# A change to a kernel

A Trainium2 kernel in raw Bass. Each change is traced through the code before it is run; then its result is given, and at the end why.

## The inputs

From the reference program:

~~~python
kernel_name = 'mk_adaln_attn_ffn_d1_seqx_r8_47e517'
~~~

The reference program's inputs, by name, type and shape:

~~~text
x: float32 [4, 256, 256]
fside_BxSxS_0: float32 [4, 256, 256]
cond_512: float32 [4, 64]
L0_cond_w: float32 [256]
L0_cond_u: float32 [256]
L0_attn_W_K: float32 [16, 128, 256]
L0_attn_W_Q: float32 [16, 128, 256]
L0_attn_W_V: float32 [16, 128, 256]
L0_attn_W_O: float32 [256, 2048]
L0_cond2_w: float32 [256]
L0_cond2_u: float32 [256]
L0_ffn_gate_w: float32 [8, 256]
L0_ffn_expert_w: float32 [8, 256, 256]
L0_ffn_expert_b: float32 [8, 256]
~~~

## The kernel

This version passes the check below. Parts that the changes do not touch are left out, as marked.

~~~python
import concourse.bass as bass
import concourse.mybir as mybir
from concourse.alu_op_type import AluOpType as ALU
ACT = mybir.ActivationFunctionType
AX = mybir.AxisListType
F32, F32R, F16 = mybir.dt.float32, mybir.dt.float32r, mybir.dt.float16
BF16, U32 = mybir.dt.bfloat16, mybir.dt.uint32
P = 128
B, T, C = 4, 256, 256
TD = 64
H, DH = 16, 128
E = 8
CB = C // P
N = B * T
PAIR = 2 * T
NPAIR = B // 2
GROUPS, GH = 4, 4
HEADS = NPAIR * GH
TB = PAIR // P
SLOT = CB * GH * DH
SLOT_Q, SLOT_K, SLOT_V, SLOT_O = range(4)
EXPERT_SLOTS = (SLOT_V, SLOT_Q, SLOT_K, SLOT_O)
SCALE = float(DH) ** -0.5
MASKED = -1e10
LIFT = 2.0 ** 15
PROJ_AHEAD = TB + 2
PROJ_GROUP = HEADS * 2 + NPAIR * TB
UNITS_GROUP = HEADS * 2
ZO_GROUP = HEADS + NPAIR * CB
COND1_DVE, COND1_ACT, COND1_POOL = 16, 4, 5
GATE_STEPS = 3 + 4 * TB
COND2_DVE, COND2_ACT, COND2_POOL = 17, 3, 5
def head_plan(group):
    proj, zo = 0, (1 + CB if group == "first" else 0)
    steps = []
    for p in range(NPAIR):
        for h in range(GH):
            last_pair = group == "last" and p == NPAIR - 1
            step = {"p": p, "h": h, "hd": p * GH + h}
            step["next_qk"] = not (last_pair and h == GH - 1)
            if step["next_qk"]:
                step["q"] = proj
                proj += 1
                step["k"] = proj
                proj += 1
            step["v"] = []
            chunks = ([[], [], [0, 1], [2, 3]] if group == "first" else [[0], [], [1], [2, 3]]) if p == 0 else [[], [], [0, 1], [2, 3]]
            if not last_pair:
                for t in chunks[h]:
                    step["v"].append((t, proj))
                    proj += 1
            step["o"] = []
            if h == 1 and not (group == "first" and p == 0):
                for c in range(CB):
                    step["o"].append((c, zo))
                    zo += 1
            step["prev"] = not (group == "first" and p == 0 and h == 0)
            step["prev_h"], step["prev_p"] = (h - 1) % GH, p if h else 1 - p
            step["prev_units"] = [2 * step["hd"] - 2, 2 * step["hd"] - 1] if step["prev"] else []
            step["z"] = zo
            zo += step["prev"]
            steps.append(step)
    return steps
FIRST, MIDDLE, LAST = head_plan("first"), head_plan("middle"), head_plan("last")
PROJ_TOTAL = PROJ_AHEAD + PROJ_GROUP * (GROUPS - 1) + max(s["k"] for s in LAST if s["next_qk"]) + 1
def zo_base(g):
    return ZO_GROUP * g - 1 - CB
ZO_UNITS = zo_base(GROUPS)
ZO_TOTAL = ZO_UNITS + 1
ZO_X0 = zo_base(GROUPS - 1) + LAST[GH + 1]["o"][-1][1] + 1
def proj_base(g):
    return PROJ_GROUP * g + PROJ_AHEAD
def proj_bank(i):
    return i % 3
def zo_bank(i):
    return (i + zo_base(0)) % 2
def last_event(plan, p, kind):
    return max(e for s in plan if s["p"] == p for _, e in s[kind])
def build(nc, ctx, ap):
    def sb(name, shape, dt):
        return ctx.enter_context(nc.sbuf_tensor(name, shape, dt))
    def sem(name):
        return ctx.enter_context(nc.semaphore(name))
# ... lines 84 to 108 left out
    qk_hi = sb("qk_hi", [P, 2, 2, PAIR], F32R)
# ... lines 110 to 116 left out
    rsum = sb("rsum", [P, 2, 2], F32)
    prob = sb("prob", [P, 2, 3 * P], F32)
    prob16 = sb("prob16", [P, 2, 2, 3 * P], F16)
    pT = sb("pT", [P, 2, 2, 4 * P], F32R)
# ... lines 121 to 133 left out
    def ps(name, dt=F32):
        return ctx.enter_context(nc.psum_tensor(name, [P, 512 if dt == F32 else 1024], dt))
# ... lines 136 to 144 left out
    consts = sem("consts")
    const_step = sem("const_step")
    pre_dve, pre_act = sem("pre_dve"), sem("pre_act")
    c1_dve, c1_act, c1_pool = ([sem(f"c1_{n}{k}") for k in range(2)] for n in ("dve", "act", "pool"))
    c2_dve, c2_act, c2_pool = sem("c2_dve"), sem("c2_act"), sem("c2_pool")
    yhi_done, ylo_done = sem("yhi_done"), sem("ylo_done")
# ... lines 151 to 154 left out
    summed, recipd, halved_hi, halved = sem("summed"), sem("recipd"), sem("halved_hi"), sem("halved")
# ... lines 156 to 163 left out
    def _(sp):
        sp.dma_start(wu[:], ap["wu"]).then_inc(in_small, 16)
        sp.dma_start(temb[:], ap["temb"].partition_broadcast(P)).then_inc(in_small, 16)
        sp.dma_start(fT[:, :, 0:PAIR], ap["fT"][:, :, 0:PAIR]).then_inc(in_f0, 16)
        sp.dma_start(xT[:, :, 0:PAIR], ap["xT"][:, :, 0:PAIR]).then_inc(in_x0, 16)
        def load(g):
            if g:
                sp.wait_ge(wlo_v, g)
            sp.dma_start(raw[:, SLOT_V], ap["weights"][g, :, SLOT_V]).then_inc(raw_v, 16)
            if g:
                sp.wait_ge(wlo_qk, g * GH)
            sp.dma_start(raw[:, SLOT_Q:SLOT_K + 1], ap["weights"][g, :, SLOT_Q:SLOT_K + 1]).then_inc(raw_qk, 16)
            if g:
                sp.wait_ge(wlo_o, g)
            sp.dma_start(raw[:, SLOT_O], ap["weights"][g, :, SLOT_O]).then_inc(raw_o, 16)
        load(0)
        sp.dma_start(fT[:, :, PAIR:N], ap["fT"][:, :, PAIR:N]).then_inc(in_f1, 16)
        sp.dma_start(xT[:, :, PAIR:N], ap["xT"][:, :, PAIR:N]).then_inc(in_x1, 16)
        sp.dma_start(gate_w[:], ap["gate_w"]).then_inc(in_late, 16)
        sp.dma_start(expert_b[:], ap["expert_b"]).then_inc(in_late, 16)
        for g in range(1, GROUPS + 1):
            load(g)
        for k in range(NPAIR * TB):
            sp.wait_ge(expert_read, (k // TB) * 4 * TB + 3 * TB + k % TB + 1)
            sp.dma_start(ap["out"][k * P:(k + 1) * P, :], acc[:, k, :]).then_inc(stored, 16)
        sp.wait_ge(stored, 16 * NPAIR * TB)
    EK, EUK, EKV, DF, DB, NF, NB = range(7)
    VCOPY = tiles[:, 1, 6]
    def keys(b):
        return fT[:, :, bass.ds(b * T, T)] if not isinstance(b, int) else fT[:, :, b * T:(b + 1) * T]
    def cols(t, b):
        return t[:, :, bass.ds(b * T, T)] if not isinstance(b, int) else t[:, :, b * T:(b + 1) * T]
    def col(t, b):
        return t[:, bass.ds(b, 1)] if not isinstance(b, int) else t[:, b:b + 1]
    def dec(w, c, b):
        d = decay[:, w, c]
        return (d[:, bass.ds(b, 1)] if not isinstance(b, int) else d[:, b:b + 1]).to_broadcast([P, T])
    def steps_of(b, w):
        if w == 0:
            k = b % 2
            n = b // 2
            return (lambda i: tiles[:, k, i]), (c1_dve[k], c1_act[k], c1_pool[k]), (n * COND1_DVE, n * COND1_ACT, n * COND1_POOL)
        return (lambda i: tiles[:, 0, i]), (c2_dve, c2_act, c2_pool), (b * COND2_DVE, b * COND2_ACT, b * COND2_POOL)
    def cond_dve(dve, b, w):
        tile, (done, act, pool), (d0, a0, p0) = steps_of(b, w)
        f = keys(b)
        if w == 0 and b >= 2:
            dve.wait_ge(done, d0)
            dve.wait_ge(act, a0)
            dve.wait_ge(pool, p0)
            dve.wait_ge(yhi_done, b - 1)
            dve.wait_ge(ylo_done, b - 1)
        if w == 1:
            dve.wait_ge(c1_dve[0], 2 * COND1_DVE)
            dve.wait_ge(c1_dve[1], 2 * COND1_DVE)
            dve.wait_ge(yhi_done, B)
            dve.wait_ge(ylo_done, B)
            if not isinstance(b, int) or b > 0:
                dve.wait_ge(done, d0)
                dve.wait_ge(pool, p0)
        if w == 0:
            dve.wait_ge(in_f0 if b < 2 else in_f1, 16)
        dve.tensor_scalar(tile(EK), f, 30.0, None, ALU.min).then_inc(done, 1)
        for c in range(CB):
            dve.tensor_scalar(tile(EUK)[:, c], f[:, c], wu[:, 2 * w + 1, c:c + 1], 30.0, ALU.add, ALU.min).then_inc(done, 1)
        yield
        dve.wait_ge(act, a0 + 1)
        for c in range(CB):
            dve.tensor_tensor_scan(tile(DF)[:, c], dec(w, c, b), tile(EK)[:, c], 0.0, ALU.mult, ALU.add).then_inc(done, 1)
        for c in range(CB):
            dve.tensor_tensor_scan(tile(DB)[:, c][:, ::-1], dec(w, c, b), tile(EK)[:, c][:, ::-1], 0.0, ALU.mult, ALU.add).then_inc(done, 1)
        yield
        dve.wait_ge(pool, p0 + 1)
        for c in range(CB):
            dve.tensor_tensor_scan(tile(NF)[:, c], dec(w, c, b), tile(EKV)[:, c], 0.0, ALU.mult, ALU.add).then_inc(done, 1)
        for c in range(CB):
            dve.tensor_tensor_scan(tile(NB)[:, c][:, ::-1], dec(w, c, b), tile(EKV)[:, c][:, ::-1], 0.0, ALU.mult, ALU.add).then_inc(done, 1)
        yield
        dve.wait_ge(done, d0 + 7)
        dve.tensor_tensor(tile(DF), tile(DF), tile(DB), ALU.add).then_inc(done, 1)
        dve.wait_ge(pool, p0 + 2)
        dve.wait_ge(done, d0 + 12)
        dve.tensor_tensor(tile(DF), tile(DF), tile(EUK), ALU.add).then_inc(done, 1)
        yield
        if w == 0:
            dve.wait_ge(act, a0 + 4)
            dve.wait_ge(done, d0 + 13)
            dve.scalar_tensor_tensor(tile(DF), tile(DF), 1e-8, tile(EK), ALU.max, ALU.mult).then_inc(done, 1)
            dve.wait_ge(done, d0 + 14)
            dve.reciprocal(tile(DB), tile(DF)).then_inc(done, 1)
            yield
            dve.wait_ge(done, d0 + 15)
            dve.wait_ge(pool, p0 + 5)
            dve.scalar_tensor_tensor(tile(NB), tile(NF), col(tout, b), tile(DB), ALU.mult, ALU.mult).then_inc(done, 1)
            yield
        else:
            dve.wait_ge(done, d0 + 13)
            dve.tensor_scalar(tile(DF), tile(DF), 1e-8, None, ALU.max).then_inc(done, 1)
            dve.wait_ge(done, d0 + 14)
            dve.reciprocal(tile(DB)[:, 0], tile(DF)[:, 0]).then_inc(done, 1)
            yield
            dve.reciprocal(tile(DB)[:, 1], tile(DF)[:, 1]).then_inc(done, 1)
            yield
            dve.wait_ge(pool, p0 + 5)
            dve.wait_ge(done, d0 + 16)
            dve.scalar_tensor_tensor(cols(ratio2, b), tile(NF), col(tout, b), tile(DB), ALU.mult, ALU.mult).then_inc(done, 1)
            yield
    def cond_act(act, b, w):
        tile, (dve, done, pool), (d0, a0, p0) = steps_of(b, w)
        act.wait_ge(dve, d0 + 1)
        act.activation(tile(EK), tile(EK), ACT.Exp).then_inc(done, 1)
        if w == 1:
            act.activation(VCOPY, keys(b), ACT.Copy).then_inc(done, 1)
        act.wait_ge(dve, d0 + 3)
        act.activation(tile(EUK), tile(EUK), ACT.Exp).then_inc(done, 1)
        yield
        if w == 0:
            act.wait_ge(in_x0 if b < 2 else in_x1, 16)
            act.wait_ge(dve, d0 + 7)
            act.wait_ge(pool, p0 + 2)
            act.activation(tile(EK), cols(xT, b), ACT.Exp, scale=-1.0).then_inc(done, 1)
            act.wait_ge(done, a0 + 3)
            act.activation(tile(EK), tile(EK), ACT.Copy, bias=1.0).then_inc(done, 1)
            yield
            act.wait_ge(dve, d0 + COND1_DVE)
            act.activation(cols(y_hi, b), tile(NB), ACT.Copy).then_inc(yhi_done, 1)
            yield
    def cond_pool(pool, b, w):
        tile, (dve, act, done), (d0, a0, p0) = steps_of(b, w)
        f = keys(b) if w == 0 else VCOPY
        if w == 1:
            pool.wait_ge(act, a0 + 2)
        pool.wait_ge(act, a0 + 1)
        pool.tensor_tensor(tile(EKV), tile(EK), f, ALU.mult).then_inc(done, 1)
        pool.wait_ge(act, a0 + 2 + w)
        pool.tensor_tensor(tile(EUK), tile(EUK), tile(EK), ALU.subtract).then_inc(done, 1)
        yield
        pool.wait_ge(dve, d0 + 11)
        pool.tensor_tensor(tile(NF), tile(NF), tile(NB), ALU.add).then_inc(done, 1)
        pool.wait_ge(done, p0 + 2)
        pool.tensor_tensor(tile(EKV), tile(EUK), f, ALU.mult).then_inc(done, 1)
        pool.wait_ge(done, p0 + 4)
        pool.tensor_tensor(tile(NF), tile(NF), tile(EKV), ALU.add).then_inc(done, 1)
        yield
        if w == 0:
            pool.wait_ge(yhi_done, b + 1)
            pool.tensor_tensor(cols(y_lo, b), tile(NB), cols(y_hi, b).bitcast(F32), ALU.subtract).then_inc(ylo_done, 1)
            yield
    def weights_of(kind, h=None):
        if kind == "qk":
            return lambda t: t[:, SLOT_Q:SLOT_K + 1, :, h * DH:(h + 1) * DH]
        return lambda t: t[:, SLOT_V if kind == "v" else SLOT_O]
    ROWS = ((slice(0, P), 0), (slice(P, 3 * P), 1))
    @block.gpsimd
    def _(pool):
        pool.memset(identf[:], 0.0).then_inc(const_step, 1)
        pool.memset(ident16[:], 0.0).then_inc(const_step, 1)
        pool.memset(identb[:], 0.0).then_inc(const_step, 1)
        pool.memset(negmask[:], 0.0).then_inc(const_step, 1)
        pool.wait_ge(const_step, 4)
        for m in (identf, ident16, identb):
            pool.affine_select(out=m[:], in_=m[:], compare_op=ALU.not_equal, fill=1.0, base=0,
                               pattern=[[-1, P]], channel_multiplier=1).then_inc(consts, 1)
        pool.affine_select(out=negmask[:], in_=negmask[:], compare_op=ALU.is_ge, fill=MASKED, base=0,
                           pattern=[[-1, P]], channel_multiplier=1).then_inc(consts, 1)
        for e in range(E):
            pool.memset(iota[:, e:e + 1], float(e)).then_inc(consts, 1)
        def refill(kind, g, h=None):
            view = weights_of(kind, h)
            hi, lo = {"v": (whi_v, wlo_v), "qk": (whi_qk, wlo_qk), "o": (whi_o, wlo_o)}[kind]
            pool.wait_ge(hi, (g * GH + h if kind == "qk" else g) + 1)
            pool.tensor_tensor(view(w_lo), view(raw), view(w_hi).bitcast(F32), ALU.subtract).then_inc(lo, 1)
        c = [cond_pool(pool, b, 0) for b in range(B)]
        next(c[0])
        next(c[1])
        refill("v", 0)
        next(c[0])
        next(c[0])
        next(c[1])
        refill("qk", 0, 0)
        next(c[1])
        for h in range(1, GH):
            refill("qk", 0, h)
        def group(g):
            if isinstance(g, int) and g == 0:
                for b in (2, 3, 2, 2, 3, 3):
                    next(c[b])
            else:
                for _ in cond_pool(pool, g, 1):
                    pass
            refill("o", g)
            refill("v", g + 1)
            refill("qk", g + 1, 0)
            refill("qk", g + 1, 1)
            if isinstance(g, int) and g == 0:
                for _ in cond_pool(pool, 0, 1):
                    pass
            refill("qk", g + 1, 2)
            refill("qk", g + 1, 3)
        group(0)
        with pool.Fori(1, GROUPS) as g:
            group(g)
        refill("o", GROUPS)
    @block.scalar
    def _(act):
        act.wait_ge(in_small, 32)
        act.activation(ew[:], wu[:, 0:4:2], ACT.Exp).then_inc(pre_act, 1)
        act.wait_ge(pre_act, 1)
        act.activation(ew[:], ew[:], ACT.Exp, scale=-1.0).then_inc(pre_act, 1)
        act.wait_ge(pre_dve, 1)
        act.activation(tf[:], tsum[:], ACT.Exp, scale=-1.0).then_inc(pre_act, 1)
        def refill(kind, g, h=None, freed=None):
            view = weights_of(kind, h)
            landed, hi = {"v": (raw_v, whi_v), "qk": (raw_qk, whi_qk), "o": (raw_o, whi_o)}[kind]
            act.wait_ge(landed, g * 16 + 16)
            if freed is not None:
                act.wait_ge(*freed)
            act.activation(view(w_hi), view(raw), ACT.Copy).then_inc(hi, 1)
        def high_part(g, hd, k):
            if k == 0:
                act.wait_ge(recipd, g * HEADS + hd + 1)
            if not (isinstance(g, int) and g == 0 and hd == 0):
                act.wait_ge(transposed, g * UNITS_GROUP + 2 * hd + k - 1)
            for c, q in ROWS:
                act.activation(prob16[:, k, 0, c], prob[:, k, c], ACT.Copy, scale=rsum[:, k, q:q + 1]).then_inc(halved_hi, 1)
        def project_hi(out, i, bank):
            act.wait_ge(projected, i + 1)
            act.activation(out, psA[bank][:], ACT.Copy).then_inc(proj_hi, 1)
        c = [cond_act(act, b, 0) for b in range(B)]
        next(c[0])
        next(c[1])
        refill("v", 0)
        next(c[0])
        refill("qk", 0, 0)
        next(c[1])
        for h in range(1, GH):
            refill("qk", 0, h)
        next(c[0])
        refill("o", 0)
        next(c[1])
        for t in range(TB):
            project_hi(v_hi[:, 0, t], t, proj_bank(t))
        for j in range(2):
            project_hi(qk_hi[:, 0, j], TB + j, proj_bank(TB + j))
        def transposed_copy(g, k):
            act.wait_ge(transposed, g * UNITS_GROUP + k + 1)
            act.activation(pT[:, k % 2, :, P:4 * P], psT[:, 0:6 * P].rearrange("p (a n) -> p a n", a=2),
                           ACT.Copy).then_inc(pT_ready, 1)
        def z_high(h, i, bank):
            act.wait_ge(zo_done, i + 1)
            act.activation(z_hi[:, h], psZ[bank][:], ACT.Copy, scale=1.0 / LIFT).then_inc(z_hi_done, 1)
        def group(g, plan, extra):
            for s in plan:
                hd, par = s["hd"], (s["hd"] + 1) % 2
                if s["prev"]:
                    transposed_copy(g, s["prev_units"][0])
                act.wait_ge(ntopped, g * HEADS + hd + 1)
                for k in (0, 1):
                    act.activation(prob[:, k, 0:P], psS[k][:, 0:P], ACT.Exp, scale=SCALE,
                                   bias=ntop[:, k, 0:1], accum_out=ssum[:, k, 0:1])
                    act.activation(prob[:, k, P:3 * P], psS[k][:, 2 * P:4 * P], ACT.Exp, scale=SCALE,
                                   bias=ntop[:, k, 1:2], accum_out=ssum[:, k, 1:2]).then_inc(exped, 1)
                if s["next_qk"]:
                    project_hi(qk_hi[:, par, 0], proj_base(g) + s["q"], proj_bank(s["q"]))
                if s["prev"]:
                    transposed_copy(g, s["prev_units"][1])
                if s["next_qk"]:
                    project_hi(qk_hi[:, par, 1], proj_base(g) + s["k"], proj_bank(s["k"]))
                high_part(g, hd, 0)
                high_part(g, hd, 1)
                for f in extra.get((s["p"], s["h"], "a"), ()):
                    f()
                def z():
                    if s["prev"]:
                        z_high(s["prev_h"], zo_base(g) + s["z"], zo_bank(s["z"]))
                if s["h"] == 0:
                    z()
                for t, i in s["v"]:
                    project_hi(v_hi[:, 1 - s["p"], t], proj_base(g) + i, proj_bank(i))
                if s["h"]:
                    z()
                for f in extra.get((s["p"], s["h"], "c"), ()):
                    f()
        def extras(g, plan):
            first = isinstance(g, int) and g == 0
            c2 = cond_act(act, g, 1)
            out = {
                (1, 0, "a"): [lambda: refill("v", g + 1, freed=(projected, proj_base(g) + last_event(plan, 0, "v") + 1))],
                (1, 0, "c"): [lambda: refill("qk", g + 1, 0, (projected, proj_base(g) + plan[3]["k"] + 1))],
                (1, 1, "a"): [lambda: refill("qk", g + 1, 1, (projected, proj_base(g) + plan[4]["k"] + 1))],
                (1, 2, "a"): [lambda: refill("qk", g + 1, 2, (projected, proj_base(g) + plan[5]["k"] + 1))],
                (1, 3, "a"): [lambda: refill("qk", g + 1, 3, (projected, proj_base(g) + plan[6]["k"] + 1))],
            }
            if first:
                out[(0, 0, "a")] = [lambda: next(c[2]), lambda: next(c[3])]
                out[(0, 0, "c")] = [lambda: next(c[2])]
                out[(0, 1, "a")] = [lambda: next(c[3])]
                out[(0, 1, "c")] = [lambda: next(c[2])]
                out[(0, 2, "c")] = [lambda: next(c[3])]
                out[(1, 1, "c")] = [lambda: next(c2)]
            else:
                out[(0, 0, "c")] = [lambda: next(c2)]
                out[(0, 2, "a")] = [lambda: refill("o", g, freed=(zo_done, zo_base(g) + MIDDLE[1]["o"][-1][1] + 1))]
            if plan is LAST:
                out[(1, 1, "c")] = [lambda: y2_sigmoid(0), lambda: y2_sigmoid(1)]
                out[(1, 2, "c")] = [lambda: y2_hi(0), lambda: y2_hi(1)]
            return out
        def y2_sigmoid(b):
            act.wait_ge(zo_read, ZO_X0 if b < 2 else ZO_TOTAL + CB)
            act.activation(cols(y2, b), cols(xT, b), ACT.Sigmoid).then_inc(sigmoid2, 1)
        def y2_hi(b):
            act.wait_ge(y2_done, b + 1)
            act.wait_ge(projected, proj_base(GROUPS - 1) + LAST[2]["k"] + 1 if b < 2 else PROJ_TOTAL)
            act.activation(cols(y_hi, b), cols(y2, b), ACT.Copy).then_inc(y2hi_done, 1)
        group(0, FIRST, extras(0, FIRST))
        with act.Fori(1, GROUPS - 1) as g:
            group(g, MIDDLE, extras(g, MIDDLE))
        group(GROUPS - 1, LAST, extras(GROUPS - 1, LAST))
        for k in (-2, -1):
            transposed_copy(GROUPS, k)
        def gate_softmax(p):
            act.wait_ge(gate_step, p * GATE_STEPS + 2 + 2 * TB)
            act.activation(gw2[:], gap[:], ACT.Sigmoid).then_inc(gate_soft, 1)
            act.activation(gw1[:], gap[:], ACT.Sigmoid, scale=-1.0).then_inc(gate_soft, 1)
        def copies(p):
            act.wait_ge(gT_done, p + 1)
            act.activation(gatesT[:, p], psG[0:E, :], ACT.Copy).then_inc(gT_copied, 1)
            for k in range(2):
                act.wait_ge(based, 2 * p + k + 1)
                act.activation(acc[:, p * TB + 2 * k:p * TB + 2 * k + 2],
                               psB[k][:].rearrange("p (a n) -> p a n", a=2), ACT.Copy).then_inc(base_copied, 1)
        gate_softmax(0)
        z_high(GH - 1, ZO_UNITS, zo_bank(ZO_GROUP))
        copies(0)
        for b in range(2, 4):
            y2_sigmoid(b)
        refill("o", GROUPS, freed=(zo_done, ZO_TOTAL + CB))
        for b in range(2, 4):
            y2_hi(b)
        gate_softmax(1)
        copies(1)
    @block.vector
    def _(dve):
        dve.wait_ge(in_small, 32)
        dve.tensor_reduce(tsum[:], temb[:], AX.X, ALU.add).then_inc(pre_dve, 1)
        dve.wait_ge(pre_act, 3)
        dve.tensor_scalar(tf[:], tf[:], 1.0, None, ALU.add).then_inc(pre_dve, 1)
        dve.wait_ge(pre_dve, 2)
        dve.reciprocal(tf[:], tf[:]).then_inc(pre_dve, 1)
        dve.wait_ge(pre_dve, 3)
        dve.tensor_scalar(tdec[:], tf[:], 0.5, 0.5, ALU.mult, ALU.add).then_inc(pre_dve, 1)
        dve.tensor_scalar(tout[:], tf[:], 0.2, 0.8, ALU.mult, ALU.add).then_inc(pre_dve, 1)
        dve.wait_ge(pre_dve, 5)
        for w in range(2):
            for c in range(CB):
                dve.tensor_scalar(decay[:, w, c], tdec[:], ew[:, w, c:c + 1], None, ALU.mult).then_inc(pre_dve, 1)
        dve.memset(pT[:, :, :, 0:P].bitcast(F32), 0.0).then_inc(pre_dve, 1)
        dve.wait_ge(pre_dve, 10)
        def project_lo(out, hi, i, bank):
            dve.wait_ge(proj_hi, i + 1)
            dve.tensor_tensor(out, psA[bank][:], hi.bitcast(F32), ALU.subtract).then_inc(proj_lo, 1)
        c = [cond_dve(dve, b, 0) for b in range(B)]
        for b in (0, 1, 0, 1, 0, 0, 0, 1, 0, 1, 1, 1):
            next(c[b])
        for t in range(TB):
            project_lo(v_lo[:, 0, t], v_hi[:, 0, t], t, proj_bank(t))
        for j in range(2):
            project_lo(qk_lo[:, 0, j], qk_hi[:, 0, j], TB + j, proj_bank(TB + j))
        def maxima(g, hd):
            for k in (0, 1):
                dve.wait_ge(scored, g * UNITS_GROUP + 2 * hd + k + 1)
                dve.tensor_reduce(top[:, k, 0:1], psS[k][:, 0:P], AX.X, ALU.max).then_inc(topped, 1)
                dve.tensor_reduce(top[:, k, 1:2], psS[k][:, 2 * P:4 * P], AX.X, ALU.max).then_inc(topped, 1)
            dve.wait_ge(topped, 4 * (g * HEADS + hd + 1))
            dve.tensor_scalar(ntop[:], top[:], -SCALE, None, ALU.mult).then_inc(ntopped, 1)
        def sums(g, hd):
            dve.wait_ge(exped, 2 * (g * HEADS + hd + 1))
            dve.tensor_scalar(ssmall[:], ssum[:], 1.0 / LIFT, None, ALU.mult).then_inc(summed, 1)
        def reciprocals(g, hd):
            dve.wait_ge(summed, g * HEADS + hd + 1)
            dve.reciprocal(rsum[:], ssmall[:]).then_inc(recipd, 1)
        def low_part(g, hd, k):
            dve.wait_ge(halved_hi, 2 * (g * UNITS_GROUP + 2 * hd + k) + 2)
            for c, q in ROWS:
                dve.scalar_tensor_tensor(prob16[:, k, 1, c], prob[:, k, c], rsum[:, k, q:q + 1], prob16[:, k, 0, c],
                                         ALU.mult, ALU.subtract).then_inc(halved, 1)
        def add_output(p, c, i, bank):
            dve.wait_ge(zo_done, i + 1)
            dve.wait_ge(zo_read, i)
            x = xT[:, c, p * PAIR:(p + 1) * PAIR]
            dve.tensor_tensor(x, psZ[bank][:], x, ALU.add).then_inc(zo_read, 1)
        def z_low(h, n, bank):
            dve.wait_ge(z_hi_done, n)
            dve.scalar_tensor_tensor(z_lo[:, h], psZ[bank][:], 1.0 / LIFT, z_hi[:, h].bitcast(F32),
                                     ALU.mult, ALU.subtract).then_inc(zo_read, 1)
        def group(g, plan, extra):
            for s in plan:
                hd, par = s["hd"], (s["hd"] + 1) % 2
                maxima(g, hd)
                if hd > 1:
                    z_low((hd - 2) % GH, g * HEADS + hd - 1, zo_bank(plan[hd - 1]["z"]))
                elif not (isinstance(g, int) and g == 0):
                    z_low((hd - 2) % GH, g * HEADS + hd - 1, zo_bank(plan[hd - 1]["z"] if hd else -1))
                if s["next_qk"]:
                    project_lo(qk_lo[:, par, 0], qk_hi[:, par, 0], proj_base(g) + s["q"], proj_bank(s["q"]))
                sums(g, hd)
                if s["next_qk"]:
                    project_lo(qk_lo[:, par, 1], qk_hi[:, par, 1], proj_base(g) + s["k"], proj_bank(s["k"]))
                reciprocals(g, hd)
                low_part(g, hd, 0)
                low_part(g, hd, 1)
                outputs = [lambda c=c, i=i: add_output(1 - s["p"], c, zo_base(g) + i, zo_bank(i)) for c, i in s["o"]]
                for f in outputs[:1] + extra.get((s["p"], s["h"], "a"), []) + outputs[1:]:
                    f()
                for t, i in s["v"]:
                    project_lo(v_lo[:, 1 - s["p"], t], v_hi[:, 1 - s["p"], t], proj_base(g) + i, proj_bank(i))
                for f in extra.get((s["p"], s["h"], "c"), ()):
                    f()
        def extras(g, plan):
            c2 = cond_dve(dve, g, 1)
            n2 = lambda: next(c2)
            if isinstance(g, int) and g == 0:
                n0, n1 = lambda: next(c[2]), lambda: next(c[3])
                out = {(0, 0, "a"): [n0, n1], (0, 0, "c"): [n0, n0, n0], (0, 1, "a"): [n1, n0], (0, 1, "c"): [n0, n1],
                       (0, 2, "a"): [n1, n1], (0, 2, "c"): [n1],
                       (1, 1, "a"): [n2], (1, 1, "c"): [n2], (1, 2, "a"): [n2], (1, 2, "c"): [n2],
                       (1, 3, "a"): [n2], (1, 3, "c"): [n2, n2]}
            else:
                out = {(0, 0, "a"): [n2], (0, 1, "a"): [n2, n2], (0, 1, "c"): [n2], (1, 1, "a"): [n2, n2], (1, 1, "c"): [n2]}
            if plan is LAST:
                out[(1, 2, "a")] = [lambda: y2_product(0), lambda: y2_product(1)]
                out[(1, 3, "a")] = [lambda: y2_lo(0), lambda: y2_lo(1)]
            return out
        def y2_product(b):
            dve.wait_ge(sigmoid2, b + 1)
            dve.wait_ge(c2_dve, (b + 1) * COND2_DVE)
            dve.tensor_tensor(cols(y2, b), cols(y2, b), cols(ratio2, b), ALU.mult).then_inc(y2_done, 1)
        def y2_lo(b):
            dve.wait_ge(y2hi_done, b + 1)
            dve.tensor_tensor(cols(y_lo, b), cols(y2, b), cols(y_hi, b).bitcast(F32), ALU.subtract).then_inc(y2lo_done, 1)
        group(0, FIRST, extras(0, FIRST))
        with dve.Fori(1, GROUPS - 1) as g:
            group(g, MIDDLE, extras(g, MIDDLE))
        group(GROUPS - 1, LAST, extras(GROUPS - 1, LAST))
        z_low(GH - 2, GROUPS * HEADS - 1, zo_bank(-1))
        def gate(p):
            n = [p * GATE_STEPS]
            def step(ins):
                n[0] += 1
                ins.then_inc(gate_step, 1)
# ... lines 614 to 633 left out
        def add_experts(j):
# ... lines 635 to 640 left out
            for e in range(2):
                if e:
                    dve.wait_ge(expert_half, j + 1)
                ins = dve.scalar_tensor_tensor(a, psE[j % 4][:, e * C:(e + 1) * C], gates[:, p, t, 2 * slot + e:2 * slot + e + 1],
                                               a, ALU.mult, ALU.add)
                ins.then_inc(expert_read if e else expert_half, 1)
        gate(0)
        z_low(GH - 1, GROUPS * HEADS, zo_bank(ZO_GROUP))
# ... lines 649 to 656 left out
    def _(pe):
        def three(out, pairs, start=True, stop=True):
            n = len(pairs)
            for k, ((ah, al), (bh, bl)) in enumerate(pairs):
                pe.matmul(out, ah, bh, start=start and k == 0, stop=False)
                pe.matmul(out, ah, bl, start=False, stop=False)
                ins = pe.matmul(out, al, bh, start=False, stop=stop and k == n - 1)
            return ins
        def both(hi, lo, *index):
            return hi[index], lo[index]
        def bank_free(i):
            if not (isinstance(i, int) and i < 3):
                pe.wait_ge(proj_lo, i - 2)
        def project_qk(j, h, p, i, bank):
            bank_free(i)
            three(psA[bank][:], [(both(w_hi, w_lo, slice(None), SLOT_Q + j, c, slice(h * DH, (h + 1) * DH)),
                                  both(y_hi, y_lo, slice(None), c, slice(p * PAIR, (p + 1) * PAIR)))
                                 for c in range(CB)]).then_inc(projected, 1)
        def project_v(t, p, i, bank):
            bank_free(i)
            k = p * PAIR + t * P
            three(psA[bank][:], [(both(y_hi, y_lo, slice(None), c, slice(k, k + P)),
                                  both(w_hi, w_lo, slice(None), SLOT_V, c)) for c in range(CB)]).then_inc(projected, 1)
        def scores(g, k, par):
            b = k % 2
            if not (isinstance(g, int) and g * UNITS_GROUP + k < 2):
                pe.wait_ge(exped, g * UNITS_GROUP + k - 1)
            for q in range(2):
                out, tokens = psS[b][:, q * T:(q + 1) * T], slice(b * T + q * P, b * T + q * P + P)
                keys_hi, keys_lo = (t[:, par, 1, b * T:(b + 1) * T] for t in (qk_hi, qk_lo))
                pe.matmul(out, qk_hi[:, par, 0, tokens], keys_hi, start=True, stop=False)
                pe.matmul(out, qk_hi[:, par, 0, tokens], keys_lo, start=False, stop=False)
                pe.matmul(out[:, q * P:(q + 1) * P], identb[:], negmask[:], start=False, stop=False)
                ins = pe.matmul(out, qk_lo[:, par, 0, tokens], keys_hi, start=False, stop=True)
            ins.then_inc(scored, 1)
        def transposes(g, k):
            u = k % 2
            pe.wait_ge(halved, 2 * (g * UNITS_GROUP + k + 1))
            if not (isinstance(g, int) and g * UNITS_GROUP + k < 1):
                pe.wait_ge(pT_ready, g * UNITS_GROUP + k)
            for part in range(2):
                for n, c in enumerate((2, 0, 1)):
                    o = (part * 3 + n) * P
                    ins = pe.transpose(psT[:, o:o + P], prob16[:, u, part, c * P:(c + 1) * P], ident16[:])
            ins.then_inc(transposed, 1)
        def zo_free(i):
            if not (isinstance(i, int) and i < 2):
                pe.wait_ge(zo_read, i - 1)
        def values(n, h, p, i, bank):
            zo_free(i)
            for b in range(2):
                pe.wait_ge(pT_ready, n + b + 1)
                ins = three(psZ[bank][:, b * T:(b + 1) * T],
                            [(both(v_hi, v_lo, slice(None), p, 2 * b + kb, slice(h * DH, (h + 1) * DH)),
                              (pT[:, b, 0, (1 - kb) * T:(2 - kb) * T], pT[:, b, 1, (1 - kb) * T:(2 - kb) * T]))
                             for kb in range(2)])
            ins.then_inc(zo_done, 1)
        def output(c, i, bank):
            zo_free(i)
            pe.wait_ge(zo_read, i - c)
            three(psZ[bank][:], [(both(w_o_hi, w_o_lo, slice(None), h, slice(c * P, (c + 1) * P)),
                                  both(z_hi, z_lo, slice(None), h)) for h in range(GH)]).then_inc(zo_done, 1)
        w_o_hi = w_hi[:, SLOT_O].rearrange("p c n -> p (c n)").rearrange("p (h n) -> p h n", h=GH)
        w_o_lo = w_lo[:, SLOT_O].rearrange("p c n -> p (c n)").rearrange("p (h n) -> p h n", h=GH)
        pe.wait_ge(yhi_done, 2)
        pe.wait_ge(ylo_done, 2)
        pe.wait_ge(wlo_v, 1)
        for t in range(TB):
            project_v(t, 0, t, proj_bank(t))
        pe.wait_ge(wlo_qk, 1)
        for j in range(2):
            project_qk(j, 0, 0, TB + j, proj_bank(TB + j))
        pe.wait_ge(consts, 4 + E)
        pe.wait_ge(pre_dve, 10)
        def group(g, plan):
            for s in plan:
                p, h, par = s["p"], s["h"], s["hd"] % 2
                units = [2 * s["hd"], 2 * s["hd"] + 1]
                if s["hd"]:
                    pe.wait_ge(proj_lo, proj_base(g) + plan[s["hd"] - 1]["k"] + 1)
                elif isinstance(g, int) and g == 0:
                    pe.wait_ge(proj_lo, PROJ_AHEAD)
                else:
                    pe.wait_ge(proj_lo, proj_base(g) - PROJ_GROUP + MIDDLE[-1]["k"] + 1)
                for k in units:
                    scores(g, k, par)
                if s["prev"]:
                    transposes(g, s["prev_units"][0])
                nh, np_ = (h + 1) % GH, (p if h < GH - 1 else 1 - p)
                ng = g if s["hd"] < HEADS - 1 else g + 1
                if s["next_qk"]:
                    pe.wait_ge(wlo_qk, ng * GH + nh + 1)
                    if isinstance(g, int) and g == 0 and p == 0 and h == GH - 1:
                        pe.wait_ge(yhi_done, 4)
                        pe.wait_ge(ylo_done, 4)
                    project_qk(0, nh, np_, proj_base(g) + s["q"], proj_bank(s["q"]))
                if s["prev"]:
                    transposes(g, s["prev_units"][1])
                if not s["next_qk"]:
                    logits(0)
                if s["next_qk"]:
                    project_qk(1, nh, np_, proj_base(g) + s["k"], proj_bank(s["k"]))
                for c, i in s["o"]:
                    pe.wait_ge(wlo_o, g + (1 if p == 1 else 0))
                    output(c, zo_base(g) + i, zo_bank(i))
                def z():
                    if s["prev"]:
                        values(g * UNITS_GROUP + s["prev_units"][0], s["prev_h"], s["prev_p"],
                               zo_base(g) + s["z"], zo_bank(s["z"]))
                if h == 0:
                    z()
                for t, i in s["v"]:
                    if isinstance(g, int) and g == 0 and p == 0:
                        pe.wait_ge(yhi_done, 3 + t // 2)
                        pe.wait_ge(ylo_done, 3 + t // 2)
                    pe.wait_ge(wlo_v, g + 1 + p)
                    project_v(t, 1 - p, proj_base(g) + i, proj_bank(i))
                if h:
                    z()
        def logits(p):
            pe.wait_ge(in_late, 32)
            pe.wait_ge(y2_done, 2 * p + 2)
            if p == 0:
                pe.wait_ge(proj_lo, PROJ_TOTAL)
            else:
                pe.wait_ge(gT_copied, p)
            for t in range(TB):
                for c in range(CB):
                    n = p * PAIR + t * P
                    ins = pe.matmul(psG[:, t * E:(t + 1) * E], y2[:, c, n:n + P], gate_w[:, c], start=c == 0, stop=c == CB - 1)
            ins.then_inc(logits_done, 1)
        def gates_turn(p):
            pe.wait_ge(gates_done, p + 1)
            if p:
                pe.wait_ge(gT_copied, p)
            for t in range(TB):
                ins = pe.transpose(psG[0:E, t * P:(t + 1) * P], gates[:, p, t], identf[:])
            ins.then_inc(gT_done, 1)
        def base(p):
            pe.wait_ge(gT_copied, p + 1)
            if p == 0:
                pe.wait_ge(exped, GROUPS * UNITS_GROUP)
            else:
                pe.wait_ge(base_copied, 2 * p)
# ... lines 801 to 809 left out
        def experts(j):
# ... lines 811 to 817 left out
            if j < 4 * TB:
                if slot == 0:
                    pe.wait_ge(wlo_v, GROUPS + 1)
                elif slot < 3:
                    pe.wait_ge(wlo_qk, (GROUPS + 1) * GH)
                else:
                    pe.wait_ge(wlo_o, GROUPS + 1)
            pe.wait_ge(y2lo_done, 2 * p + t // 2 + 1)
            n = p * PAIR + t * P
            three(psE[j % 4][:], [(both(y_hi, y_lo, slice(None), c, slice(n, n + P)),
                                both(w_hi, w_lo, slice(None), EXPERT_SLOTS[slot], c)) for c in range(CB)]).then_inc(expert_done, 1)
        group(0, FIRST)
        with pe.Fori(1, GROUPS - 1) as g:
# ... lines 831 to 838 left out
        base(0)
        pe.wait_ge(wlo_o, GROUPS)
        for c in range(CB):
            output(c, ZO_TOTAL + c, zo_bank(ZO_GROUP + 1 + c))
# ... lines 843 to 853 left out
    def channels_first(a):
        return np.ascontiguousarray(a.reshape(N, CB, P).transpose(2, 1, 0))
    def by_channel(a):
        return a.reshape(a.shape[0], CB, P).transpose(2, 1, 0)
# ... lines 858 to 877 left out
def kernel(**inputs):
# ... lines 879 to 884 left out
    aps = {n: nc.dram_tensor("in_" + n, a.shape, F32, kind="ExternalInput").ap() for n, a in arrays.items()}
    aps["out"] = nc.dram_tensor("out", (N, C), F32, kind="ExternalOutput").ap()
# ... lines 887 to 891 left out
~~~

## The check

Each version is built for the chip and then run in the instruction-level simulator with its race detector on. The run must end, and the outputs must be finite and agree with the reference within bounds. A version can fail by a data race, a semaphore race, a deadlock, NaN or inf, wrong values, a read of memory that it has not written, or a refusal by the build. The simulator fills memory that was never written with NaN and refuses most reads of bytes that still belong to an earlier tile.

## Change 1, to the kernel above

~~~diff
--- before.py
+++ after.py
@@ -27,7 +27,7 @@
 PROJ_GROUP = HEADS * 2 + NPAIR * TB
 UNITS_GROUP = HEADS * 2
 ZO_GROUP = HEADS + NPAIR * CB
-COND1_DVE, COND1_ACT, COND1_POOL = 16, 4, 5
+COND1_DVE, COND1_ACT, COND1_POOL = 17, 4, 5
 GATE_STEPS = 3 + 4 * TB
 COND2_DVE, COND2_ACT, COND2_POOL = 17, 3, 5
 def head_plan(group):
@@ -250,10 +250,12 @@
             dve.wait_ge(done, d0 + 13)
             dve.scalar_tensor_tensor(tile(DF), tile(DF), 1e-8, tile(EK), ALU.max, ALU.mult).then_inc(done, 1)
             dve.wait_ge(done, d0 + 14)
-            dve.reciprocal(tile(DB), tile(DF)).then_inc(done, 1)
+            dve.reciprocal(tile(DB)[:, 0], tile(DF)[:, 0]).then_inc(done, 1)
             yield
-            dve.wait_ge(done, d0 + 15)
+            dve.reciprocal(tile(DB)[:, 1], tile(DF)[:, 1]).then_inc(done, 1)
+            yield
             dve.wait_ge(pool, p0 + 5)
+            dve.wait_ge(done, d0 + 16)
             dve.scalar_tensor_tensor(tile(NB), tile(NF), col(tout, b), tile(DB), ALU.mult, ALU.mult).then_inc(done, 1)
             yield
         else:
@@ -313,7 +315,6 @@
         if kind == "qk":
             return lambda t: t[:, SLOT_Q:SLOT_K + 1, :, h * DH:(h + 1) * DH]
         return lambda t: t[:, SLOT_V if kind == "v" else SLOT_O]
-    ROWS = ((slice(0, P), 0), (slice(P, 3 * P), 1))
     @block.gpsimd
     def _(pool):
         pool.memset(identf[:], 0.0).then_inc(const_step, 1)
@@ -326,6 +327,7 @@
                                pattern=[[-1, P]], channel_multiplier=1).then_inc(consts, 1)
         pool.affine_select(out=negmask[:], in_=negmask[:], compare_op=ALU.is_ge, fill=MASKED, base=0,
                            pattern=[[-1, P]], channel_multiplier=1).then_inc(consts, 1)
+        pool.memset(pT[:, :, :, 0:P].bitcast(F32), 0.0).then_inc(consts, 1)
         for e in range(E):
             pool.memset(iota[:, e:e + 1], float(e)).then_inc(consts, 1)
         def refill(kind, g, h=None):
@@ -336,8 +338,8 @@
         c = [cond_pool(pool, b, 0) for b in range(B)]
         next(c[0])
         next(c[1])
+        next(c[0])
         refill("v", 0)
-        next(c[0])
         next(c[0])
         next(c[1])
         refill("qk", 0, 0)
@@ -379,13 +381,6 @@
             if freed is not None:
                 act.wait_ge(*freed)
             act.activation(view(w_hi), view(raw), ACT.Copy).then_inc(hi, 1)
-        def high_part(g, hd, k):
-            if k == 0:
-                act.wait_ge(recipd, g * HEADS + hd + 1)
-            if not (isinstance(g, int) and g == 0 and hd == 0):
-                act.wait_ge(transposed, g * UNITS_GROUP + 2 * hd + k - 1)
-            for c, q in ROWS:
-                act.activation(prob16[:, k, 0, c], prob[:, k, c], ACT.Copy, scale=rsum[:, k, q:q + 1]).then_inc(halved_hi, 1)
         def project_hi(out, i, bank):
             act.wait_ge(projected, i + 1)
             act.activation(out, psA[bank][:], ACT.Copy).then_inc(proj_hi, 1)
@@ -425,12 +420,10 @@
                                    bias=ntop[:, k, 1:2], accum_out=ssum[:, k, 1:2]).then_inc(exped, 1)
                 if s["next_qk"]:
                     project_hi(qk_hi[:, par, 0], proj_base(g) + s["q"], proj_bank(s["q"]))
+                if s["next_qk"]:
+                    project_hi(qk_hi[:, par, 1], proj_base(g) + s["k"], proj_bank(s["k"]))
                 if s["prev"]:
                     transposed_copy(g, s["prev_units"][1])
-                if s["next_qk"]:
-                    project_hi(qk_hi[:, par, 1], proj_base(g) + s["k"], proj_bank(s["k"]))
-                high_part(g, hd, 0)
-                high_part(g, hd, 1)
                 for f in extra.get((s["p"], s["h"], "a"), ()):
                     f()
                 def z():
@@ -460,9 +453,9 @@
                 out[(0, 1, "a")] = [lambda: next(c[3])]
                 out[(0, 1, "c")] = [lambda: next(c[2])]
                 out[(0, 2, "c")] = [lambda: next(c[3])]
-                out[(1, 1, "c")] = [lambda: next(c2)]
+                out[(1, 0, "a")].append(lambda: next(c2))
             else:
-                out[(0, 0, "c")] = [lambda: next(c2)]
+                out[(0, 0, "a")] = [lambda: next(c2)]
                 out[(0, 2, "a")] = [lambda: refill("o", g, freed=(zo_done, zo_base(g) + MIDDLE[1]["o"][-1][1] + 1))]
             if plan is LAST:
                 out[(1, 1, "c")] = [lambda: y2_sigmoid(0), lambda: y2_sigmoid(1)]
@@ -479,8 +472,6 @@
         with act.Fori(1, GROUPS - 1) as g:
             group(g, MIDDLE, extras(g, MIDDLE))
         group(GROUPS - 1, LAST, extras(GROUPS - 1, LAST))
-        for k in (-2, -1):
-            transposed_copy(GROUPS, k)
         def gate_softmax(p):
             act.wait_ge(gate_step, p * GATE_STEPS + 2 + 2 * TB)
             act.activation(gw2[:], gap[:], ACT.Sigmoid).then_inc(gate_soft, 1)
@@ -493,6 +484,8 @@
                 act.activation(acc[:, p * TB + 2 * k:p * TB + 2 * k + 2],
                                psB[k][:].rearrange("p (a n) -> p a n", a=2), ACT.Copy).then_inc(base_copied, 1)
         gate_softmax(0)
+        for k in (-2, -1):
+            transposed_copy(GROUPS, k)
         z_high(GH - 1, ZO_UNITS, zo_bank(ZO_GROUP))
         copies(0)
         for b in range(2, 4):
@@ -517,13 +510,12 @@
         for w in range(2):
             for c in range(CB):
                 dve.tensor_scalar(decay[:, w, c], tdec[:], ew[:, w, c:c + 1], None, ALU.mult).then_inc(pre_dve, 1)
-        dve.memset(pT[:, :, :, 0:P].bitcast(F32), 0.0).then_inc(pre_dve, 1)
-        dve.wait_ge(pre_dve, 10)
+        dve.wait_ge(pre_dve, 9)
         def project_lo(out, hi, i, bank):
             dve.wait_ge(proj_hi, i + 1)
             dve.tensor_tensor(out, psA[bank][:], hi.bitcast(F32), ALU.subtract).then_inc(proj_lo, 1)
         c = [cond_dve(dve, b, 0) for b in range(B)]
-        for b in (0, 1, 0, 1, 0, 0, 0, 1, 0, 1, 1, 1):
+        for b in (0, 1, 0, 1, 0, 0, 0, 0, 0, 1, 1, 1, 1, 1):
             next(c[b])
         for t in range(TB):
             project_lo(v_lo[:, 0, t], v_hi[:, 0, t], t, proj_bank(t))
@@ -542,6 +534,14 @@
         def reciprocals(g, hd):
             dve.wait_ge(summed, g * HEADS + hd + 1)
             dve.reciprocal(rsum[:], ssmall[:]).then_inc(recipd, 1)
+        ROWS = ((slice(0, P), 0), (slice(P, 3 * P), 1))
+        def high_part(g, hd, k):
+            if k == 0:
+                dve.wait_ge(recipd, g * HEADS + hd + 1)
+            if not (isinstance(g, int) and g == 0 and hd == 0):
+                dve.wait_ge(transposed, g * UNITS_GROUP + 2 * hd + k - 1)
+            for c, q in ROWS:
+                dve.tensor_scalar(prob16[:, k, 0, c], prob[:, k, c], rsum[:, k, q:q + 1], None, ALU.mult).then_inc(halved_hi, 1)
         def low_part(g, hd, k):
             dve.wait_ge(halved_hi, 2 * (g * UNITS_GROUP + 2 * hd + k) + 2)
             for c, q in ROWS:
@@ -564,12 +564,16 @@
                     z_low((hd - 2) % GH, g * HEADS + hd - 1, zo_bank(plan[hd - 1]["z"]))
                 elif not (isinstance(g, int) and g == 0):
                     z_low((hd - 2) % GH, g * HEADS + hd - 1, zo_bank(plan[hd - 1]["z"] if hd else -1))
+                for f in extra.get((s["p"], s["h"], "m"), ()):
+                    f()
                 if s["next_qk"]:
                     project_lo(qk_lo[:, par, 0], qk_hi[:, par, 0], proj_base(g) + s["q"], proj_bank(s["q"]))
                 sums(g, hd)
                 if s["next_qk"]:
                     project_lo(qk_lo[:, par, 1], qk_hi[:, par, 1], proj_base(g) + s["k"], proj_bank(s["k"]))
                 reciprocals(g, hd)
+                high_part(g, hd, 0)
+                high_part(g, hd, 1)
                 low_part(g, hd, 0)
                 low_part(g, hd, 1)
                 outputs = [lambda c=c, i=i: add_output(1 - s["p"], c, zo_base(g) + i, zo_bank(i)) for c, i in s["o"]]
@@ -584,12 +588,14 @@
             n2 = lambda: next(c2)
             if isinstance(g, int) and g == 0:
                 n0, n1 = lambda: next(c[2]), lambda: next(c[3])
-                out = {(0, 0, "a"): [n0, n1], (0, 0, "c"): [n0, n0, n0], (0, 1, "a"): [n1, n0], (0, 1, "c"): [n0, n1],
-                       (0, 2, "a"): [n1, n1], (0, 2, "c"): [n1],
-                       (1, 1, "a"): [n2], (1, 1, "c"): [n2], (1, 2, "a"): [n2], (1, 2, "c"): [n2],
-                       (1, 3, "a"): [n2], (1, 3, "c"): [n2, n2]}
+                out = {(0, 0, "m"): [n0, n1], (0, 0, "a"): [n0, n0], (0, 0, "c"): [n0, n1],
+                       (0, 1, "m"): [n0], (0, 1, "a"): [n0, n0], (0, 1, "c"): [n1, n1],
+                       (0, 2, "m"): [n1], (0, 2, "a"): [n1, n1],
+                       (1, 0, "m"): [n2], (1, 1, "m"): [n2], (1, 1, "a"): [n2], (1, 1, "c"): [n2],
+                       (1, 2, "m"): [n2], (1, 3, "m"): [n2], (1, 3, "c"): [n2]}
             else:
-                out = {(0, 0, "a"): [n2], (0, 1, "a"): [n2, n2], (0, 1, "c"): [n2], (1, 1, "a"): [n2, n2], (1, 1, "c"): [n2]}
+                out = {(0, 0, "m"): [n2], (0, 1, "m"): [n2], (0, 2, "m"): [n2], (0, 3, "m"): [n2],
+                       (1, 0, "m"): [n2], (1, 1, "m"): [n2], (1, 1, "a"): [n2]}
             if plan is LAST:
                 out[(1, 2, "a")] = [lambda: y2_product(0), lambda: y2_product(1)]
                 out[(1, 3, "a")] = [lambda: y2_lo(0), lambda: y2_lo(1)]
@@ -718,16 +724,15 @@
                                   both(z_hi, z_lo, slice(None), h)) for h in range(GH)]).then_inc(zo_done, 1)
         w_o_hi = w_hi[:, SLOT_O].rearrange("p c n -> p (c n)").rearrange("p (h n) -> p h n", h=GH)
         w_o_lo = w_lo[:, SLOT_O].rearrange("p c n -> p (c n)").rearrange("p (h n) -> p h n", h=GH)
-        pe.wait_ge(yhi_done, 2)
-        pe.wait_ge(ylo_done, 2)
         pe.wait_ge(wlo_v, 1)
         for t in range(TB):
+            pe.wait_ge(yhi_done, t // 2 + 1)
+            pe.wait_ge(ylo_done, t // 2 + 1)
             project_v(t, 0, t, proj_bank(t))
         pe.wait_ge(wlo_qk, 1)
         for j in range(2):
             project_qk(j, 0, 0, TB + j, proj_bank(TB + j))
-        pe.wait_ge(consts, 4 + E)
-        pe.wait_ge(pre_dve, 10)
+        pe.wait_ge(consts, 5 + E)
         def group(g, plan):
             for s in plan:
                 p, h, par = s["p"], s["h"], s["hd"] % 2
@@ -738,24 +743,24 @@
                     pe.wait_ge(proj_lo, PROJ_AHEAD)
                 else:
                     pe.wait_ge(proj_lo, proj_base(g) - PROJ_GROUP + MIDDLE[-1]["k"] + 1)
+                nh, np_ = (h + 1) % GH, (p if h < GH - 1 else 1 - p)
+                ng = g if s["hd"] < HEADS - 1 else g + 1
                 for k in units:
                     scores(g, k, par)
                 if s["prev"]:
                     transposes(g, s["prev_units"][0])
-                nh, np_ = (h + 1) % GH, (p if h < GH - 1 else 1 - p)
-                ng = g if s["hd"] < HEADS - 1 else g + 1
                 if s["next_qk"]:
                     pe.wait_ge(wlo_qk, ng * GH + nh + 1)
                     if isinstance(g, int) and g == 0 and p == 0 and h == GH - 1:
                         pe.wait_ge(yhi_done, 4)
                         pe.wait_ge(ylo_done, 4)
                     project_qk(0, nh, np_, proj_base(g) + s["q"], proj_bank(s["q"]))
+                if s["next_qk"]:
+                    project_qk(1, nh, np_, proj_base(g) + s["k"], proj_bank(s["k"]))
                 if s["prev"]:
                     transposes(g, s["prev_units"][1])
                 if not s["next_qk"]:
                     logits(0)
-                if s["next_qk"]:
-                    project_qk(1, nh, np_, proj_base(g) + s["k"], proj_bank(s["k"]))
                 for c, i in s["o"]:
                     pe.wait_ge(wlo_o, g + (1 if p == 1 else 0))
                     output(c, zo_base(g) + i, zo_bank(i))
~~~

### Trace

1. Hunks in order.
- `COND1_DVE` goes from 16 to 17.
- In `cond_dve` with w=0, the reciprocal is split into halves `[:, 0]` and `[:, 1]` of DB, with one more yield; the final product waits `d0 + 16`.
- `high_part` moves from scalar to vector, and `ROWS` moves from `build` into vector; prob16, prob, rsum, `halved_hi`, `recipd` and `transposed` are touched.
- The pT zero memset moves from vector (`pre_dve`) to gpsimd (`consts`).
- Pool takes the second step of c[0] before `refill("v", 0)`.
- In scalar's group, the k projection copy comes before the second `transposed_copy`; c2 moves to (1,0,"a") in group 0 and (0,0,"a") later.
- In the scalar tail, `transposed_copy(GROUPS, ±)` follows `gate_softmax(0)`.
- The vector prologue list grows to 14; an "m" slot is added; the extras are redistributed.
- PE waits for y per batch; it waits `consts` 5+E; `project_qk(1)` moves ahead of the second transposes.

2. Count of c1_dve. EK and EUK give 3, DF/DB scans 7, NF/NB scans 11, adds 12 and 13, the max-multiply 14, the halves 15 and 16, the product 17. Every d0 uses n*17, scalar's y_hi waits `d0 + COND1_DVE`, and w=1 waits 34. Half 1 has no new wait, but it stands after `dve.wait_ge(done, d0 + 14)` in the same stream, and DB's last reader is count 12. The product's wait for 16 covers both halves.

3. Generator steps. w=0 now has 7. The prologue list holds seven 0s and seven 1s. c[2]: m 1, a 2, c 1, (0,1,m) 1, (0,1,a) 2 = 7. c[3]: 1+1+2+1+2 = 7. c2 in group 0: seven entries; in later groups: seven. No StopIteration and no unissued step.

4. Does `high_part` on vector read finished data? prob: `sums` waits `exped` 2*(hd+1), earlier in the stream. rsum: `recipd` is waited. prob16 overwrite: unit 2hd+k needs the transposes of unit 2hd+k-2, which make `transposed` 2hd+k-1; that is the wait. `low_part` waits `halved_hi` 2*(unit)+2, and each unit gives two. The operands are fp32 SBUF into fp16 SBUF with a [P,1] scalar, legal for `tensor_scalar`.

5. What did scalar's removed waits on `recipd` and `transposed` protect? The next head's Exp overwrites prob and ssum after `ntopped`. That increment follows `maxima(hd+1)`, which stands behind both parts of head hd on vector's queue; the Trainium skill gives that queue as strict FIFO, and a held wait on `topped` also lies between. FIFO alone is not a visibility fence for a vector read-after-write, but this is an overwrite after reads, and the later reductions complete behind them. qk_hi is rewritten only after `projected`, which PE issues after `scores(hd)`; z_hi and v_hi writes follow `zo_done` and `projected`. pT writes wait `transposed`, behind the previous `values` on PE. ntop's rewrite is behind `exped` in `sums`. No protection is lost.

6. Could the PE and scalar reorder deadlock? In head hd, PE runs scores, transposes 2hd-2, q, k, transposes 2hd-1. k at index i+1 needs `proj_lo` i-1, satisfied by vector's previous head. Scalar runs copy 2hd-2, Exp, q, k, copy 2hd-1, in the same order. The second transposes need `pT_ready` 2hd-1, given by scalar's first copy. Vector's `high_part` waits for these transposes, and none of them needs vector beyond `maxima(hd)` and the previous head. Bank order is q then k everywhere. Scalar thus reaches each "a" slot without vector passing its own "m" slot.

7. Group 0 extras. Vector (0,0,m) starts c[2] and c[3]; scalar (0,0,a) exponentiates both. Vector (0,0,a) scans, with pool's EKV following scalar. Scalar (0,0,c) needs d0+7 from vector (0,0,a). Vector (0,1,m) needs a0+4 from scalar (0,0,c). Vector (0,1,a) needs pool p0+5, whose start needs d0+11 from (0,0,a). Scalar (0,1,c) then writes y_hi for b=2; PE's (0,2) v needs 3. c[3]: (0,2,m) needs scalar (0,1,a), which needs vector (0,0,c); (0,2,a) needs pool's c[3] second step, behind pool's c[2] third step, behind scalar (0,1,c). Scalar (0,2,c) gives the fourth y_hi before PE (0,3). No cycle.

8. c2 in group 0. Vector (1,0,m) has 34 on both counters; scalar (1,0,a) follows. Vector (1,1,a) needs pool p0+1, and pool is behind `refill("qk", 1, 1)`, fed by scalar (1,1,a). Scalar reaches that before its z and v work, by step 6; the `freed` count is plan[4]'s k, from the previous head. Closed. VCOPY overwrites c[3]'s NB, but vector waited `yhi_done` and `ylo_done` of 4 before the increment that scalar waits for.

9. Later groups, g=1: vector (0,0,m) waits c2_dve 17 and pool 5; scalar (0,0,a) runs; (0,1,m) scans; (0,2,m) needs pool's first product, which stands after qk refill 3 of the previous group, fed by scalar (1,3,a). (1,1,a) needs pool p0+5, which needs d0+11 from (0,2,m). In group 3 the total is 68 at (1,1,a), ahead of the y2 products.

10. Prologue. Pool's early c[0] step needs d0+11, for which vector needs only pool p0+1, already issued; scalar does `refill("v", 0)` without pool. Vector's c[0] end needs p0+5, from that same step. Pool's c[0] third step waits `yhi_done` 1, reached by scalar once c[1]'s second step has d0+7, which vector gave in its fourth list entry. PE's v tiles t=0,1 use batch 0 and wait 1; t=2,3 wait 2, and q/k come after. Each y counter is raised by one engine in batch order.

11. pT zeros. `consts` totals 3+1+1+8 = 13 = 5+E, and PE waits it before any `values`. Scalar writes only columns P to 4P. `pre_dve` without the memset is 1+4+4 = 9, the new wait. The SBUF memset is legal for gpsimd.

12. Tail. `gate_softmax(0)` needs `gate_step` 10 from vector; `logits(0)` is issued in PE's last head, before the final transposes, and `z_low(GH - 2)` needs `z_hi_done` 31 from scalar's last head. The final copies therefore do not feed it in the printed lines. gate's body and the PE tail are left out, including any other wait on `consts`.

13. No fault is found. The riskiest new access is vector's overwrite of prob16 beside PE's transposes, closed by `dve.wait_ge(transposed, g * UNITS_GROUP + 2 * hd + k - 1)`; the residual risk is the left-out tail. A pass is expected.

Verdict before the run: it passes the check (chance of passing: 88 in 100).

### Result

The version passed the check.

## Why change 1 passed

A near version deadlocked:

~~~text
DeadlockException: Deadlock detected!
simulate(): machine quiescent with 60 timeline(s) still parked — deadlock:
  core 0 I-1105: parked on SemWait { wait: SyncWait { sync_type: semaphore, id: 139, ant_name: Some("halved_hi"), wait_mode: sem_ge_imm, wait_value: Some(2), wait_reg: None }, receive_overhead_ns: 7 }
  core 0 I-166: parked on SemWait { wait: SyncWait { sync_type: semaphore, id: 115, ant_name: Some("c1_act0"), wait_mode: sem_ge_imm, wait_value: Some(5), wait_reg: None }, receive_overhead_ns: 35 }
[cut]
~~~

From that version to this one (the hunks that bear on the fault; 13 others are left out):

~~~diff
--- before.py
+++ after.py
@@ -380,11 +382,4 @@
                 act.wait_ge(*freed)
             act.activation(view(w_hi), view(raw), ACT.Copy).then_inc(hi, 1)
-        def high_part(g, hd, k):
-            if k == 0:
-                act.wait_ge(recipd, g * HEADS + hd + 1)
-            if not (isinstance(g, int) and g == 0 and hd == 0):
-                act.wait_ge(transposed, g * UNITS_GROUP + 2 * hd + k - 1)
-            for c, q in ROWS:
-                act.activation(prob16[:, k, 0, c], prob[:, k, c], ACT.Copy, scale=rsum[:, k, q:q + 1]).then_inc(halved_hi, 1)
         def project_hi(out, i, bank):
             act.wait_ge(projected, i + 1)
@@ -424,10 +419,10 @@
                     act.activation(prob[:, k, P:3 * P], psS[k][:, 2 * P:4 * P], ACT.Exp, scale=SCALE,
                                    bias=ntop[:, k, 1:2], accum_out=ssum[:, k, 1:2]).then_inc(exped, 1)
-                if s["prev"]:
-                    transposed_copy(g, s["prev_units"][1])
                 if s["next_qk"]:
                     project_hi(qk_hi[:, par, 0], proj_base(g) + s["q"], proj_bank(s["q"]))
                 if s["next_qk"]:
                     project_hi(qk_hi[:, par, 1], proj_base(g) + s["k"], proj_bank(s["k"]))
+                if s["prev"]:
+                    transposed_copy(g, s["prev_units"][1])
                 for f in extra.get((s["p"], s["h"], "a"), ()):
                     f()
@@ -541,4 +535,12 @@
             dve.wait_ge(summed, g * HEADS + hd + 1)
             dve.reciprocal(rsum[:], ssmall[:]).then_inc(recipd, 1)
+        ROWS = ((slice(0, P), 0), (slice(P, 3 * P), 1))
+        def high_part(g, hd, k):
+            if k == 0:
+                dve.wait_ge(recipd, g * HEADS + hd + 1)
+            if not (isinstance(g, int) and g == 0 and hd == 0):
+                dve.wait_ge(transposed, g * UNITS_GROUP + 2 * hd + k - 1)
+            for c, q in ROWS:
+                dve.tensor_scalar(prob16[:, k, 0, c], prob[:, k, c], rsum[:, k, q:q + 1], None, ALU.mult).then_inc(halved_hi, 1)
         def low_part(g, hd, k):
             dve.wait_ge(halved_hi, 2 * (g * UNITS_GROUP + 2 * hd + k) + 2)
@@ -569,4 +573,6 @@
                     project_lo(qk_lo[:, par, 1], qk_hi[:, par, 1], proj_base(g) + s["k"], proj_bank(s["k"]))
                 reciprocals(g, hd)
+                high_part(g, hd, 0)
+                high_part(g, hd, 1)
                 low_part(g, hd, 0)
                 low_part(g, hd, 1)
@@ -583,10 +589,12 @@
             if isinstance(g, int) and g == 0:
                 n0, n1 = lambda: next(c[2]), lambda: next(c[3])
-                out = {(0, 0, "a"): [n0, n1], (0, 0, "c"): [n0, n0, n0], (0, 1, "a"): [n1, n0], (0, 1, "c"): [n0, n1],
-                       (0, 2, "a"): [n1, n1], (0, 2, "c"): [n1],
-                       (1, 1, "a"): [n2], (1, 1, "c"): [n2], (1, 2, "a"): [n2], (1, 2, "c"): [n2],
-                       (1, 3, "a"): [n2], (1, 3, "c"): [n2, n2]}
+                out = {(0, 0, "m"): [n0, n1], (0, 0, "a"): [n0, n0], (0, 0, "c"): [n0, n1],
+                       (0, 1, "m"): [n0], (0, 1, "a"): [n0, n0], (0, 1, "c"): [n1, n1],
+                       (0, 2, "m"): [n1], (0, 2, "a"): [n1, n1],
+                       (1, 0, "m"): [n2], (1, 1, "m"): [n2], (1, 1, "a"): [n2], (1, 1, "c"): [n2],
+                       (1, 2, "m"): [n2], (1, 3, "m"): [n2], (1, 3, "c"): [n2]}
             else:
-                out = {(0, 0, "a"): [n2], (0, 1, "a"): [n2, n2], (0, 1, "c"): [n2], (1, 1, "a"): [n2, n2], (1, 1, "c"): [n2]}
+                out = {(0, 0, "m"): [n2], (0, 1, "m"): [n2], (0, 2, "m"): [n2], (0, 3, "m"): [n2],
+                       (1, 0, "m"): [n2], (1, 1, "m"): [n2], (1, 1, "a"): [n2]}
             if plan is LAST:
                 out[(1, 2, "a")] = [lambda: y2_product(0), lambda: y2_product(1)]
~~~

The riskiest place is the move of the probability split from scalar to vector. `low_part` waits `dve.wait_ge(halved_hi, 2 * (g * UNITS_GROUP + 2 * hd + k) + 2)`, and only `high_part` raises `halved_hi`. The printed calls `high_part(g, hd, 0)` and `high_part(g, hd, 1)`, now before `low_part` on vector, supply two increments per unit.

The near version lacks them: its scalar still defines `high_part`, but its scalar group runs from the projection copies straight to the extras, and its vector group runs from `reciprocals` to `low_part`. Nothing printed raises `halved_hi`.

The message fits: I-1105 is parked on `halved_hi` at 2, the first `low_part` (g, hd and k all 0). I-166 waits `c1_act0` at 5, which is a0+1 for batch 2. It is likely pool's `pool.wait_ge(act, a0 + 1)`: the near version's vector starts c[2] only at (0,0,"a"), behind the parked `low_part`.

The rule comes from the code: a wait needs an instruction that is actually issued to raise its semaphore. In the kernel before the change, scalar's two calls did this.

On vector the new overwrite of prob16 is held by `dve.wait_ge(transposed, g * UNITS_GROUP + 2 * hd + k - 1)`.

On a chip. No chip run of this version is shown, and a pass in the simulator leaves that open.

The trace in hindsight. The forecast was right. Step 4 decided it: `halved_hi` gets two increments per unit, which meets the first wait of 2, and step 6 showed that `high_part`'s wait on `transposed` closes no cycle. The recounts hold: 17 increments, seven yields per generator, `consts` at 13, `pre_dve` at 9. Step 12 rested partly on left-out lines (the gate body and the PE tail); the pass settles that the run ends with the moved final copies and that no left-out wait blocks it in the simulator.

To carry over. When a helper that raises a semaphore moves from one engine's program to another, check that its calls moved as well as its definition, and count the increments against the first wait that needs them.
